# Causal multi-head attention followed by an expert-choice mixture-of-experts layer

A Trainium2 kernel in raw Bass, and a series of changes to it. Each change is traced through the code, then its result is given.

Each engine runs its own instruction stream over one shared list of steps, first `steps()` for attention over 8 batches, then `expert_steps()` for the expert jobs, and explicit semaphores order the engines against each other. In attention, PE forms projections, scores and outputs in PSUM, scalar copies results out and applies `Exp`, vector takes maxima and adds residuals, and Pool masks and forms the low parts of split operands. The expert part gathers chosen rows of `x1`, runs two split-precision matmuls with `Gelu` between them, scales by the gate and scatter-adds into `acc`. A last stage loads each batch of `acc` into one of four `fin` slots, normalises its rows and stores them. Rings indexed by step number hold intermediate results, and counted waits keep a slot from being rewritten early.

## The inputs

The reference program's inputs, by name, type and shape:

~~~text
L0_attn_x: float32 [8, 512, 256]
L0_attn_W_key: float32 [256, 256]
L0_attn_W_query: float32 [256, 256]
L0_attn_W_value: float32 [256, 256]
L0_attn_W_proj: float32 [256, 256]
L0_ffn_router_w: float32 [8, 256]
L0_ffn_w1: float32 [8, 256, 1024]
L0_ffn_b1: float32 [8, 1024]
L0_ffn_w2: float32 [8, 1024, 256]
L0_ffn_b2: float32 [8, 256]
~~~

## The kernel

This version passes the check below. Parts that the changes do not touch are left out, as marked.

~~~python
import numpy as np
import concourse.bass as bass
from concourse import mybir
from contextlib import ExitStack
F32 = mybir.dt.float32
F32R = mybir.dt.float32r
BF16 = mybir.dt.bfloat16
I32 = mybir.dt.int32
U32 = mybir.dt.uint32
ALU = mybir.AluOpType
ACT = mybir.ActivationFunctionType
AX = mybir.AxisListType
P = 128
B, T, C = 8, 512, 256
H, D = 16, 16
E, HID = 8, 1024
CAP = int(T * 2.0 / E) + 1
KC = C // P
TT = T // P
KH = HID // P
PAIRS = H // 2
GROUPS = H // 4
VW = 32
BIG_NEG = -1.0e30
EPS = 1e-5
S_SCALE = float(C) ** -1 * float(D) ** -0.5
O_SCALE = float(C) ** -0.5 * float(C) ** -0.5
K_PARTS = (0, 0, 1, 1, 0, 2)
Q_PARTS = (0, 1, 0, 1, 2, 0)
K_RUNS = ((0, 2, 0, 0), (2, 2, 1, 0), (4, 2, 0, 2))
Q_RUNS = ((0, 2, 0, 1), (2, 2, 0, 1), (4, 1, 2, 0), (5, 1, 0, 0))
KQ = len(K_PARTS) * D
KM = KQ + 3
ST_UNITS = (((0, 0, 0),), ((0, 1, 0), (0, 3, 384)), ((0, 2, 0), (1, 2, 256)), ((1, 0, 0),), ((1, 1, 0), (1, 3, 384)))
UP = len(ST_UNITS)
ST_AT = {(h, kb): (u, c) for u, unit in enumerate(ST_UNITS) for h, kb, c in unit}
N_UNITS = [u for h0 in (0, H // 2) for u in
           [(3, h0 + h, 1) for h in range(8)] + [(2, h0 + h, 1) for h in range(8)] +
           [(1, h0 + h, 2) for h in range(0, 8, 2)] + [(0, h0 + h, 4) for h in range(0, 8, 4)]]
NU = len(N_UNITS)
N_QUARTER = NU // 4
ST_RING, N_RING, PT_RING = 3, 2, 4
STAGES = (
# ... lines 44 to 51 left out
EARLY = 6
ROUNDS = -(-CAP // 8)
ROUND_AT = [(B - 1, 2 + 3 * n) for n in range(13)] + [(B, n) for n in (1, 9, 12, 14)]
AV_PLACES = (4, 5, 6, 7)
BY_ACT = ("qk", "v", "nm", "ot", "x1t")
BY_DVE = ("onorm", "proj", "logit", "pick", "picked")
def steps():
    for i in range(-3, B + 1):
        for g in range(4):
            nat_b, nat_0 = (i + 2, 0) if g == 3 else (i + 1, (g + 1) * N_QUARTER)
            for k in range(10):
                if 0 <= i < B:
                    yield "st", i, (2 * g) * UP + k
                if 0 <= nat_b < B:
                    for n in range(N_QUARTER * k // 10, N_QUARTER * (k + 1) // 10):
                        yield "nat", nat_b, nat_0 + n
                group = i * GROUPS + g - 1
                if k in AV_PLACES and 0 <= group < B * GROUPS:
                    yield "av", group, AV_PLACES.index(k)
                for gg, kk, stage, ahead, n in STAGES:
                    if (gg, kk) == (g, k) and 0 <= i + ahead < B:
                        yield stage, i + ahead, n
                place = 10 * g + k
                if (i, place) == (B - 1, 1):
                    yield "pick", 0, 0
                if (i, place) in ROUND_AT:
                    yield "round", 0, ROUND_AT.index((i, place))
                if (i, place) == (B, 16):
                    yield "picked", 0, 0
                    yield "fetch", 0, 0
def numbers(stages):
    return {x: n for n, x in enumerate(x for x in steps() if x[0] in stages)}
def pick_round(nc, link, pool, best, at, r):
    src, eight = pool[r % 2], slice(8 * r, 8 * r + 8)
    link(nc.vector.max(best[:, eight], src[:, :]))
# ... lines 87 to 89 left out
def attention(nc, ctx, xt_d, x_d, wqkv_d, wp_d, rw_d, x1_d, acc_d, ident, scores, chosen, w1_d, w2_d, ahead):
    def sb(name, shape, dt):
        return ctx.enter_context(nc.sbuf_tensor(name, shape, dt))
    def pb(name, shape, dt=F32):
        return ctx.enter_context(nc.psum_tensor(name, shape, dt))
    def sem(name):
        return ctx.enter_context(nc.semaphore(name))
# ... lines 97 to 143 left out
    best_f = sb("best_f", [early, 8 * ROUNDS], F32)
    base_i = sb("base_i", [P, EARLY], I32)
    w_in = sem("w_in")
    w_split = sem("w_split")
    pool_step = sem("pool_step")
    consts = sem("consts")
    dve_step = sem("dve_step")
# ... lines 151 to 179 left out
    bases = sem("bases")
    part_d = nc.dram_tensor("part_d", [2, 2, 3, D, H, T], BF16).ap()
    act_no, dve_no = numbers(BY_ACT), numbers(BY_DVE)
    block = ctx.enter_context(nc.Block())
    @block.sync
    def _(sp):
        def load_xt(b):
            sp.dma_start(xt[:, :, :], xt_d[:, b * T:(b + 1) * T].rearrange("(k p) n -> p k n", p=P)).then_inc(xt_in, 16)
        load_xt(0)
        sp.dma_start(pt[:, 0, 0:3, :], wqkv_d.rearrange("(k p) n -> p k n", p=P)).then_inc(w_in, 16)
        sp.dma_start(wp[:, :, :], wp_d.rearrange("(k p) n -> p k n", p=P)).then_inc(w_in, 16)
        sp.dma_start(rw[:, :, :], rw_d.rearrange("(k p) n -> p k n", p=P)).then_inc(w_in, 16)
        for stage, b, n in steps():
            if stage == "split" and b + 1 < B:
                sp.wait_ge(x_split, b + 1)
                load_xt(b + 1)
            elif stage == "res":
                if b >= 2:
                    sp.wait_ge(x1_out, 32 * (b - 1))
                    sp.wait_ge(act_ready, act_no[("x1t", b - 2, 1)] + 1)
                sp.dma_start(res[:, b % 2, :, :], x_d[b * T:(b + 1) * T, :].rearrange("(t p) n -> p t n", p=P)).then_inc(res_in[b % 2], 16)
            elif stage == "qk":
                tile, which, half_ = 4 * b + n, n % 2, n // 2
                sp.wait_ge(qk_first, tile + 1)
                sp.wait_ge(qk_rest, tile + 1)
                if b >= 2:
                    sp.wait_ge(stack_in[half_][b % 2], 16 * (len(K_RUNS) + len(Q_RUNS)) * (b // 2))
                for part in range(3):
                    dst = part_d[which, b % 2, part, :, 8 * half_:8 * half_ + 8, :]
                    sp.dma_start(dst.rearrange("d h n -> h d n"), parts[:, tile % 2, part, :]).then_inc(parts_out[tile % 2], 16)
            elif stage == "stack":
                for parity in range(2):
                    sp.wait_ge(parts_out[parity], 48 * (2 * b + n + 1))
                if b >= 2:
                    sp.wait_ge(st_done, ((b - 2) * PAIRS + 4 * (n + 1)) * UP)
                for which, stack, runs in ((0, qst, Q_RUNS), (1, kst, K_RUNS)):
                    for at, count, first, step in runs:
                        src = part_d[which, b % 2, first:first + 1 + step * (count - 1):max(step, 1), :, 8 * n:8 * n + 8, :]
                        if step == 0:
                            src = src.to_broadcast([count, D, 8, T])
                        sp.dma_start(stack[at * D:(at + count) * D, b % 2, 8 * n:8 * n + 8, :],
                                     src.rearrange("i d h n -> i d (h n)")).then_inc(stack_in[n][b % 2], 16)
                if (b, n) == (B - 1, 1):
                    sp.wait_ge(x_split, B)
                    sp.wait_ge(qk_rest, 4 * B)
                    sp.dma_start(ahead["w1_raw"][:, :, :], w1_d[0].rearrange("(k p) n -> p k n", p=P)).then_inc(ahead["w1_in"], 16)
                    sp.dma_start(ahead["w2_raw"][:, :, :], w2_d[0].rearrange("(k p) n -> p k n", p=P)).then_inc(ahead["w2_in"], 16)
            elif stage == "nm":
                sp.wait_ge(act_free, act_no[(stage, b, n)] + 1)
                for at in range(3):
                    sp.dma_start(qst[KQ + at:KQ + at + 1, b % 2, :, :], nmt[at * H:(at + 1) * H, :]).then_inc(rows_in, 16)
            elif stage == "picked":
                sp.wait_ge(best_ready, 1)
                sp.dma_start(chosen["left_f"][0:EARLY, :], best_f[:, P:P + 1]).then_inc(left_in, 16)
                sp.dma_start(chosen["left_gate"][0:EARLY, :], best[:, P:P + 1]).then_inc(left_in, 16)
            elif stage == "x1":
                sp.wait_ge(x1_ready, TT * (b + 1))
                for dst in (x1_d, acc_d):
                    sp.dma_start(dst[b * T:(b + 1) * T, :].rearrange("(t p) n -> p t n", p=P), res[:, b % 2, :, :]).then_inc(x1_out, 16)
        sp.wait_ge(x1_out, 32 * B)
        sp.wait_ge(left_in, 32)
        sp.wait_ge(ahead["w1_in"], 16)
        sp.wait_ge(ahead["w2_in"], 16)
    @block.gpsimd
    def _(pool):
        made = [0]
        def link(ins):
            made[0] += 1
            ins.then_inc(pool_step, 1)
            pool.wait_ge(pool_step, made[0])
        link(nc.gpsimd.memset(ident[:, :], 0.0))
        link(nc.gpsimd.affine_select(out=ident[:, :], in_=ident[:, :], compare_op=ALU.not_equal, fill=1.0, base=0,
                                     pattern=[[-1, P]], channel_multiplier=1))
        nc.gpsimd.tensor_copy(ident_b[:, :], ident[:, :]).then_inc(consts, 1)
        link(nc.gpsimd.memset(tri[:, :, :], 0.0))
        nc.gpsimd.affine_select(out=tri[:, :, :], in_=tri[:, :, :], compare_op=ALU.is_ge, fill=BIG_NEG, base=0,
                                pattern=[[0, 4], [-1, P]], channel_multiplier=1).then_inc(consts, 1)
        link(nc.gpsimd.memset(half[:, :], -0.5))
        two_ones = float(np.array([0x3F803F80], np.uint32).view(np.float32)[0])
        nc.gpsimd.memset(kst[KQ:KM, :, :, :].rearrange("p a h n -> p (a h n)").bitcast(F32), two_ones).then_inc(consts, 1)
        pool.wait_ge(consts, 3)
        link(nc.gpsimd.memset(vaug[:, :, :, :, D:VW], 0.0))
        nc.gpsimd.memset(vaug[:, :, :, :, D:D + 1], 1.0).then_inc(consts, 1)
        nc.gpsimd.iota(base_i[:, :], pattern=[[T, EARLY]], base=0, channel_multiplier=0).then_inc(bases, 1)
        for stage, b, n in steps():
            if stage == "st":
                pool.wait_ge(exp_done, (b * PAIRS * UP) + n + 1)
                pair, u = n // UP, n % UP
                tiles = [c // P for _, _, c in ST_UNITS[u]]
                x = pt[:, (b * PAIRS + pair) % PT_RING, u, :].rearrange("p (j q) -> p j q", q=P)
                x = x[:, tiles[0]:tiles[-1] + 1:max(1, tiles[-1] - tiles[0]), :]
                nc.gpsimd.affine_select(out=x, in_=x, compare_op=ALU.is_ge, fill=0.0, base=0,
                                        pattern=[[0, len(tiles)], [1, P]], channel_multiplier=-1).then_inc(masked, 1)
            elif stage == "qk":
                tile = 4 * b + n
                pool.wait_ge(qk_first, tile + 1)
                pool.wait_ge(act_free, act_no[(stage, b, n)] + 1)
                if tile:
                    pool.wait_ge(qk_rest, tile)
                if tile >= 2:
                    pool.wait_ge(parts_out[tile % 2], 48 * (tile // 2))
                link(nc.gpsimd.tensor_tensor(qk_r[:, :], qk_f[:, tile % 2, :], parts[:, tile % 2, 0, :], ALU.subtract))
                link(nc.gpsimd.tensor_tensor(parts[:, tile % 2, 1, :], qk_f[:, tile % 2, :], parts[:, tile % 2, 0, :], ALU.subtract))
                nc.gpsimd.tensor_tensor(parts[:, tile % 2, 2, :], qk_r[:, :], parts[:, tile % 2, 1, :], ALU.subtract).then_inc(qk_rest, 1)
            elif stage == "split":
                pool.wait_ge(x_hi, b + 1)
                nc.gpsimd.tensor_tensor(xt_lo[:, :, :], xt[:, :, :], xt_hi[:, :, :].bitcast(F32), ALU.subtract).then_inc(x_split, 1)
            elif stage == "x1":
                pool.wait_ge(var_ready, b + 1)
                nc.gpsimd.tensor_tensor(rstd[:, :], ve[:, :], half[:, :], ALU.pow).then_inc(rstd_ready, 1)
            elif stage == "fetch":
                pool.wait_ge(dve_free, dve_no[("picked", 0, 0)] + 1)
                pool.wait_ge(x1_out, 32 * EARLY)
                for q in range(2):
                    for at, j in enumerate(CHUNKS[q]):
                        nc.gpsimd.indirect_dma_start(ahead[f"tok{q}"][:, at, :], None, x1_d[0:EARLY * T, :],
                                                     bass.IndirectOffsetOnAxis(ap=chosen["tok_no"][:, j, 0:1], axis=0)).then_inc(ahead[f"tok_in{q}"], 16)
    @block.scalar
    def _(act):
        for stage, b, n in steps():
            if stage in BY_ACT:
                act.wait_ge(act_ready, act_no[(stage, b, n)] + 1)
            if stage == "st":
                at, slot = b * PAIRS * UP + n, b * PAIRS + n // UP
                act.wait_ge(st_done, at + 1)
                if n % UP == 0 and slot >= PT_RING:
                    act.wait_ge(av_done, (slot - PT_RING) // 2 + 1)
                nc.scalar.activation(pt[:, slot % PT_RING, n % UP, :], st_ps[at % ST_RING][:, :], ACT.Exp,
                                     scale=S_SCALE).then_inc(exp_done, 1)
            elif stage == "split":
                act.wait_ge(xt_in, 16 * (b + 1))
                if b >= 1:
                    act.wait_ge(act_ready, act_no[("v", b - 1, 1)] + 1)
                    act.wait_ge(x_split, b)
                nc.scalar.activation(xt_hi[:, :, :], xt[:, :, :], ACT.Copy).then_inc(x_hi, 1)
            elif stage == "av" and n == 3:
                act.wait_ge(av_done, b + 1)
                if b >= 2:
                    last = ("onorm", (b - 2) // GROUPS, (b - 2) % GROUPS)
                    act.wait_ge(dve_ready, dve_no[last] + 1)
                nc.scalar.activation(av_sb[:, b % 2, :], av_ps[:, :], ACT.Copy).then_inc(av_out, 1)
            elif stage == "qk":
                tile = 4 * b + n
                if tile >= 2:
                    act.wait_ge(qk_rest, tile - 1)
                    act.wait_ge(parts_out[tile % 2], 48 * (tile // 2))
                nc.scalar.activation(parts[:, tile % 2, 0, :], act_ps[:, :], ACT.Copy).then_inc(qk_first, 1)
                nc.scalar.activation(qk_f[:, tile % 2, :], act_ps[:, :], ACT.Copy).then_inc(act_free, 1)
            elif stage == "v":
                if b == 0 and n == 0:
                    act.wait_ge(consts, 4)
                if b >= 3:
                    act.wait_ge(av_done, (b - 2) * GROUPS)
                src = act_ps[:, :].rearrange("p (t h d) -> p t h d", t=2, h=H)
                for t in range(2):
                    ins = nc.scalar.activation(vaug[:, b % 3, 2 * n + t, :, 0:D], src[:, t, :, :], ACT.Copy)
                ins.then_inc(act_free, 1)
            elif stage == "nm":
                if b >= 1:
                    act.wait_ge(rows_in, 48 * b)
                nc.scalar.activation(nmt[:, :], nm_ps[0:3 * H, 0:T], ACT.Copy).then_inc(act_free, 1)
            elif stage == "ot":
                if b >= 1:
                    act.wait_ge(dve_ready, dve_no[("proj", b - 1, 1)] + 1)
                nc.scalar.activation(o_t[:, n, :], act_ps[:, :], ACT.Copy).then_inc(act_free, 1)
            elif stage == "x1t":
                if b >= 1:
                    act.wait_ge(dve_ready, dve_no[("logit", b - 1, 0)] + 1)
                nc.scalar.activation(x1t[:, n, :], act_ps[:, :], ACT.Copy).then_inc(act_free, 1)
            elif stage == "logit":
                act.wait_ge(dve_free, dve_no[(stage, b, n)] + 1)
                if b >= 1:
                    act.wait_ge(scored, b)
                nc.scalar.activation(lge[:, :, :], lg[:, :, :], ACT.Exp).then_inc(lexp, 1)
    @block.vector
    def _(dve):
        made = [0]
        def link(ins):
            made[0] += 1
            ins.then_inc(dve_step, 1)
            dve.wait_ge(dve_step, made[0])
        dve.wait_ge(w_in, 48)
        raw = pt[:, 0, 0:3, :].rearrange("p a n -> p (a n)").rearrange("p (k n) -> p k n", k=KC)
        link(nc.vector.tensor_copy(w_hi[:, :, :], raw))
        nc.vector.tensor_tensor(w_lo[:, :, :], raw, w_hi[:, :, :].bitcast(F32), ALU.subtract).then_inc(w_split, 1)
        for stage, b, n in steps():
            if stage in BY_DVE:
                dve.wait_ge(dve_ready, dve_no[(stage, b, n)] + 1)
            if stage == "nat":
                qb, h0, heads = N_UNITS[n]
                at = b * NU + n
                dve.wait_ge(nat_done, at + 1)
                src = n_ps[at % N_RING][:, 0:heads * (qb + 1) * P].rearrange("p (h k) -> p h k", h=heads)
                nc.vector.tensor_reduce(out=nmax[:, b % 2, qb, h0:h0 + heads], in_=src, axis=AX.X, op=ALU.max, negate=True).then_inc(max_done, 1)
            elif stage == "nmcut":
                dve.wait_ge(max_done, NU * (b + 1))
                if b >= 1:
                    dve.wait_ge(act_ready, act_no[("nm", b - 1, 0)] + 1)
                link(nc.vector.tensor_copy(nm3[:, :, 0, :], nmax[:, b % 2, :, :]))
                link(nc.vector.tensor_tensor(nmax_r[:, :, :], nmax[:, b % 2, :, :], nm3[:, :, 0, :], ALU.subtract))
                link(nc.vector.tensor_copy(nm3[:, :, 1, :], nmax_r[:, :, :]))
                nc.vector.tensor_tensor(nm3[:, :, 2, :], nmax_r[:, :, :], nm3[:, :, 1, :], ALU.subtract).then_inc(nm_parts, 1)
            elif stage == "onorm":
                src = dve_ps[:, :].rearrange("p (t j v) -> p t j v", t=TT, j=4)
                link(nc.vector.reciprocal(rden[:, :, :], src[:, :, :, D]))
                if b >= 1 and n == 0:
                    dve.wait_ge(act_ready, act_no[("ot", b - 1, 1)] + 1)
                dst = o_nat[:, :, 4 * D * n:4 * D * (n + 1)].rearrange("p t (j d) -> p t j d", j=4)
                nc.vector.tensor_tensor(dst, src[:, :, :, 0:D], rden[:, :, :].unsqueeze(3).to_broadcast([P, TT, 4, D]), ALU.mult).then_inc(dve_free, 1)
            elif stage == "proj":
                if n == 0:
                    dve.wait_ge(res_in[b % 2], 16 * (b // 2 + 1))
                rows = res[:, b % 2, 2 * n:2 * n + 2, :].rearrange("p t c -> p (t c)")
                nc.vector.scalar_tensor_tensor(out=rows, in0=dve_ps[:, :], scalar=O_SCALE, in1=rows,
                                               op0=ALU.mult, op1=ALU.add).then_inc(dve_free, 1)
                dve.wait_ge(dve_free, dve_no[(stage, b, n)] + 1)
                for t in (2 * n, 2 * n + 1):
# ... lines 397 to 414 left out
            elif stage == "logit":
                src = dve_ps[:, 0:TT * E].rearrange("p (t e) -> p t e", t=TT)
                link(nc.vector.tensor_reduce(out=lmax[:, :], in_=src, axis=AX.X, op=ALU.max))
                if b >= 1:
                    dve.wait_ge(lexp, b)
                nc.vector.tensor_tensor(lg[:, :, :], src, lmax[:, :].unsqueeze(2).to_broadcast([P, TT, E]), ALU.subtract).then_inc(dve_free, 1)
            elif stage == "pick":
                nc.vector.tensor_copy(row_pool[0][:, :], dve_ps[0:early, :]).then_inc(dve_free, 1)
# ... lines 423 to 427 left out
            elif stage == "picked":
                dve.wait_ge(bases, 1)
                src = dve_ps[:, 0:2 * early].rearrange("p (a b e) -> p a b e", a=2, b=EARLY)
                link(nc.vector.tensor_tensor(chosen["tok_no"][:, 0:EARLY, :], src[:, 0, :, :],
                                             base_i[:, :].unsqueeze(2).to_broadcast([P, EARLY, E]), ALU.add))
                nc.vector.tensor_copy(chosen["gate"][:, 0:EARLY, :], src[:, 1, :, :]).then_inc(dve_free, 1)
            elif stage == "score":
                dve.wait_ge(lexp, b + 1)
                link(nc.vector.tensor_reduce(out=lsum[:, :], in_=lge[:, :, :], axis=AX.X, op=ALU.add))
                link(nc.vector.reciprocal(linv[:, :], lsum[:, :]))
                nc.vector.tensor_tensor(scores[:, :, b, :], lge[:, :, :], linv[:, :].unsqueeze(2).to_broadcast([P, TT, E]), ALU.mult).then_inc(scored, 1)
    @block.tensor
    def _(pe):
        pe.wait_ge(consts, 4)
        pe.wait_ge(w_in, 48)
        pe.wait_ge(w_split, 1)
        for stage, b, n in steps():
            if stage in BY_ACT and act_no[(stage, b, n)]:
                pe.wait_ge(act_free, act_no[(stage, b, n)])
            if stage in BY_DVE and dve_no[(stage, b, n)]:
                pe.wait_ge(dve_free, dve_no[(stage, b, n)])
            if stage == "st":
                at = b * PAIRS * UP + n
                pair, u = n // UP, n % UP
                if n == 0:
                    pe.wait_ge(rows_in, 48 * (b + 1))
                if at >= ST_RING:
                    pe.wait_ge(exp_done, at - ST_RING + 1)
                for hh, kb, c in ST_UNITS[u]:
                    h = 2 * pair + hh
# ... lines 458 to 460 left out
            elif stage == "nat":
                qb, h0, heads = N_UNITS[n]
                at = b * NU + n
                if n % (NU // 2) == 0:
                    pe.wait_ge(stack_in[n // (NU // 2)][b % 2], 16 * (len(K_RUNS) + len(Q_RUNS)) * (b // 2 + 1))
                if at >= N_RING:
                    pe.wait_ge(max_done, at - N_RING + 1)
# ... lines 468 to 478 left out
            elif stage == "av":
                seq, group = b // GROUPS, b % GROUPS
                if n == 0:
# ... lines 482 to 484 left out
                    if group == 0:
                        pe.wait_ge(act_free, act_no[("v", seq, 1)] + 1)
                for j in range(4):
                    h = 4 * group + j
# ... lines 489 to 500 left out
            elif stage == "qk":
                which, half_ = n % 2, n // 2
                pe.wait_ge(x_split, b + 1)
                cols = slice(which * C + half_ * P, which * C + half_ * P + P)
                for at, (w, x) in enumerate(((w_hi, xt_hi), (w_hi, xt_lo), (w_lo, xt_hi))):
                    for k in range(KC):
                        ins = nc.tensor.matmul(act_ps[:, :], w[:, k, cols], x[:, k, :], start=at + k == 0, stop=at == 2 and k == KC - 1)
                ins.then_inc(act_ready, 1)
            elif stage == "v":
                for t in range(2):
                    toks = slice((2 * n + t) * P, (2 * n + t + 1) * P)
                    for at, (w, x) in enumerate(((w_hi, xt_hi), (w_hi, xt_lo), (w_lo, xt_hi))):
                        for k in range(KC):
                            ins = nc.tensor.matmul(act_ps[:, t * C:(t + 1) * C], x[:, k, toks], w[:, k, 2 * C:3 * C],
                                                   start=at + k == 0, stop=at == 2 and k == KC - 1)
                ins.then_inc(act_ready, 1)
            elif stage == "nm":
# ... lines 518 to 524 left out
                    ins = nc.tensor.transpose(act_ps[:, t * P:(t + 1) * P], o_nat[:, t, n * P:(n + 1) * P], ident[:, :])
                ins.then_inc(act_ready, 1)
            elif stage == "proj":
                pe.wait_ge(act_free, act_no[("ot", b, 1)] + 1)
                for t in range(2):
                    toks = slice((2 * n + t) * P, (2 * n + t + 1) * P)
                    for k in range(KC):
# ... lines 532 to 544 left out
            elif stage == "picked":
                pe.wait_ge(best_ready, 1)
                nc.tensor.transpose(dve_ps[:, 0:early], best_f[:, 0:P], ident[0:early, 0:early])
                nc.tensor.transpose(dve_ps[:, early:2 * early], best[:, 0:P], ident[0:early, 0:early]).then_inc(dve_ready, 1)
            elif stage == "logit":
                pe.wait_ge(act_free, act_no[("x1t", b, 1)] + 1)
                for t in range(TT):
                    for k in range(KC):
# ... lines 553 to 555 left out
LEFT = B
CHUNKS = ((0, 1, 2), (3, 4, 5), (6, 7, LEFT))
NC = len(CHUNKS)
LATE = B - EARLY
JOBS = [(0, 0), (0, 1), (1, 0), (1, 1), (0, 2), (1, 2)] + [(e, c) for e in range(2, E - 1) for c in range(NC)]
JOBS += [(E - 1, c) for c in (2, 0, 1)]
NQ = len(JOBS)
H_RING, Y_RING, TOK_RING, G_RING = 3, 2, 3, 3
TURN_AT, FETCH_AT = 6, 7
PICKED_AT = (2, 1)
ROUNDS_IN = (5, 6, 6)
DOWN_AT = (2, 5, 8)
def rows_of(tile):
    return B if tile == LEFT else P
def job(q):
    e, c = JOBS[q]
    return e, CHUNKS[c], sum(rows_of(j) for j in CHUNKS[c])
FIRST_JOB = {e: min(q for q in range(NQ) if JOBS[q][0] == e) for e in range(E)}
LAST_JOB = {e: max(q for q in range(NQ) if JOBS[q][0] == e) for e in range(E)}
FINISH = [((NQ - 2, 0), "load", 6), ((NQ - 2, 1), "load", 7), ((NQ - 2, 4), "norm", 6), ((NQ - 2, 7), "norm", 7),
          ((NQ - 1, 0), "load", 0), ((NQ - 1, 1), "load", 1), ((NQ - 1, 3), "load", 2), ((NQ - 1, 4), "norm", 0),
          ((NQ - 1, 5), "load", 3), ((NQ - 1, 8), "load", 4), ((NQ - 1, 9), "load", 5)]
FINISH += [((NQ - 1, 9), "norm", b) for b in range(1, 6)]
FIN_NO = {b: n for n, b in enumerate(b for _, stage, b in FINISH if stage == "load")}
FIN_RING = 4
def cut_at(stage, e):
    if stage == "cut1":
        return FIRST_JOB[e] - 2, 1
    return max(FIRST_JOB[e] - 2, LAST_JOB[e - 2] + 1 if e >= 2 else 0), 4
# ... lines 585 to 624 left out
ADDS = adds_before()
def experts(nc, ctx, x1_d, acc_d, w1_d, b1_d, w2_d, b2_d, out_d, ident, scores, chosen, ahead):
    def sb(name, shape, dt):
        return ctx.enter_context(nc.sbuf_tensor(name, shape, dt))
    def sem(name):
        return ctx.enter_context(nc.semaphore(name))
# ... lines 631 to 652 left out
    y = sb("y", [P, B + 1, C], F32)
    fin = sb("fin", [P, FIN_RING, TT, C], F32)
    stats2 = sb("stats2", [P, TT, 6], F32)
    mv2 = sb("mv2", [P, FIN_RING, TT, 2], F32)
    ve2 = sb("ve2", [P, FIN_RING, TT], F32)
    nmean = sb("nmean", [P, FIN_RING, TT], F32)
    half2 = sb("half2", [P, TT], F32)
    rstd2 = sb("rstd2", [P, FIN_RING, TT], F32)
    shift2 = sb("shift2", [P, FIN_RING, TT], F32)
    h_ps = [ctx.enter_context(nc.psum_tensor(f"h_ps{n}", [P, T], F32)) for n in range(H_RING)]
    y_ps = [ctx.enter_context(nc.psum_tensor(f"y_ps{n}", [P, T], F32)) for n in range(Y_RING)]
    tp_ps = [ctx.enter_context(nc.psum_tensor(f"tp_ps{n}", [P, T], F32)) for n in range(KC)]
    pick_ps = ctx.enter_context(nc.psum_tensor("pick_ps", [P, T], F32))
# ... lines 666 to 694 left out
    def _(sp):
        def load_w1(e):
            sp.wait_ge(w1_cut, e)
            sp.dma_start(w1_raw[:, :, :], w1_d[e].rearrange("(k p) n -> p k n", p=P)).then_inc(w1_in, 16)
        def load_w2(e):
            sp.wait_ge(w2_cut, e)
            sp.dma_start(w2_raw[:, :, :], w2_d[e].rearrange("(k p) n -> p k n", p=P)).then_inc(w2_in, 16)
        sp.dma_start(b1[:, :, :], b1_d.rearrange("p (e m) -> p e m", e=E)).then_inc(bias_in, 16)
        sp.dma_start(b2[:, :, :], b2_d.rearrange("e c -> (e c)").rearrange("(o n) -> o n", o=1).to_broadcast([P, E * C])).then_inc(bias_in, 16)
        for stage, q, n in expert_steps():
            if stage == "cut1" and q + 1 < E:
                load_w1(q + 1)
            elif stage == "cut2" and q + 1 < E:
                load_w2(q + 1)
            elif stage == "load":
                at = FIN_NO[q]
                sp.wait_ge(added[q], 16 * E)
                sp.wait_ge(added[LEFT], 16 * E)
                if at >= FIN_RING:
                    sp.wait_ge(fin_out[at % FIN_RING], 16 * (at // FIN_RING))
                sp.dma_start(fin[:, at % FIN_RING, :, :], acc_d[q * T:(q + 1) * T, :].rearrange("(t p) n -> p t n", p=P)).then_inc(fin_in[at % FIN_RING], 16)
            elif stage == "picked":
                sp.wait_ge(best_ready, 1)
                sp.dma_start(left_f[EARLY:B, :], best_f[:, P:P + 1]).then_inc(left_in, 16)
                sp.dma_start(left_gate[EARLY:B, :], best[:, P:P + 1]).then_inc(left_in, 16)
        for n in range(FIN_RING):
            sp.wait_ge(fin_out[n], 16 * B // FIN_RING)
    @block.gpsimd
    def _(pool):
        def choice(e, j):
            return left_no[:, e:e + 1] if j == LEFT else tok_no[:, j, e:e + 1]
        def gather(q):
            e, tiles, _ = job(q)
            if q >= TOK_RING:
                pool.wait_ge(tp_done, KC * (q - TOK_RING + 1))
            if LEFT in tiles:
                pool.wait_ge(picked, 2)
            for at, j in enumerate(tiles):
                nc.gpsimd.indirect_dma_start(tok[q % TOK_RING][0:rows_of(j), at, :], None, x1_d[:, :],
                                             bass.IndirectOffsetOnAxis(ap=choice(e, j), axis=0)).then_inc(tok_in[q % TOK_RING], 16)
        nc.gpsimd.iota(base_i[:, :, :], pattern=[[T, LATE], [0, E]], base=EARLY * T, channel_multiplier=0).then_inc(bases, 1)
        nc.gpsimd.iota(lbase_i[:, :], pattern=[[0, E]], base=0, channel_multiplier=T).then_inc(bases, 1)
        nc.gpsimd.memset(half2[:, :], -0.5).then_inc(bases, 1)
        gather(2)
        for stage, q, n in expert_steps():
            if stage == "fetch":
                gather(q)
            elif stage in ("cut1", "cut2") and q:
                raw, hi, lo, top, done = ((w1_raw, w1_hi, w1_lo, w1_top, w1_cut) if stage == "cut1" else
                                          (w2_raw, w2_hi, w2_lo, w2_top, w2_cut))
                pool.wait_ge(top, q + 1)
                nc.gpsimd.tensor_tensor(lo[:, q % 2, :, :], raw[:, :, :], hi[:, q % 2, :, :].bitcast(F32), ALU.subtract).then_inc(done, 1)
            elif stage == "down":
                e, tiles, _ = job(q)
                j = tiles[n]
                pool.wait_ge(y_ready, 3 * q + n + 1)
                for other, count in ADDS[q, j].items():
                    if count:
                        pool.wait_ge(added[other], 16 * count)
                nc.gpsimd.indirect_dma_start(acc_d[:, :], bass.IndirectOffsetOnAxis(ap=choice(e, j), axis=0),
                                             y[0:rows_of(j), j, :], None, compute_op=ALU.add).then_inc(added[j], 16)
            elif stage == "norm":
                at = FIN_NO[q]
                pool.wait_ge(bases, 3)
                pool.wait_ge(fin_var, 2 * (at + 1))
                if at >= FIN_RING:
                    pool.wait_ge(fin_done, TT * (at - FIN_RING + 1))
                nc.gpsimd.tensor_tensor(rstd2[:, at % FIN_RING, :], ve2[:, at % FIN_RING, :], half2[:, :], ALU.pow).then_inc(fin_rstd, 1)
                pool.wait_ge(fin_rstd, 2 * at + 1)
                nc.gpsimd.tensor_tensor(shift2[:, at % FIN_RING, :], nmean[:, at % FIN_RING, :], rstd2[:, at % FIN_RING, :], ALU.mult).then_inc(fin_rstd, 1)
    @block.scalar
    def _(act):
        for stage, q, n in expert_steps():
            if stage == "turn":
                _, _, cols = job(q)
                for k in range(KC):
                    act.wait_ge(tp_done, KC * q + k + 1)
                    if q >= TOK_RING:
                        act.wait_ge(h_done, KH * (q - TOK_RING + 1))
                    nc.scalar.activation(tt_hi[:, q % TOK_RING, k, 0:cols], tp_ps[k][:, 0:cols], ACT.Copy).then_inc(tp_hi, 1)
            elif stage == "up":
                e, _, cols = job(q)
                at = KH * q + n
                if at == 0:
                    act.wait_ge(bias_in, 32)
                act.wait_ge(h_done, at + 1)
                if at >= G_RING:
                    act.wait_ge(g_lo, at - G_RING + 1)
                nc.scalar.activation(g[:, at % G_RING, 0:cols], h_ps[at % H_RING][:, 0:cols], ACT.Gelu,
                                     bias=b1[:, e, n:n + 1]).then_inc(g_done, 1)
                if q >= 2 and n == 0:
                    act.wait_ge(y_done, 3 * (q - 1))
                act.wait_ge(g_done, at + 1)
                nc.scalar.activation(h_hi[:, q % 2, n, 0:cols], g[:, at % G_RING, 0:cols], ACT.Copy).then_inc(g_hi, 1)
            elif stage in ("cut1", "cut2"):
                raw, hi, came, done = (w1_raw, w1_hi, w1_in, w1_top) if stage == "cut1" else (w2_raw, w2_hi, w2_in, w2_top)
                if q >= 2 and stage == "cut1":
                    act.wait_ge(h_done, KH * (LAST_JOB[q - 2] + 1))
                elif q >= 2:
                    act.wait_ge(y_done, 3 * (LAST_JOB[q - 2] + 1))
                act.wait_ge(came, 16 * (q + 1))
                nc.scalar.activation(hi[:, q % 2, :, :], raw[:, :, :], ACT.Copy).then_inc(done, 1)
        for b, at in FIN_NO.items():
            act.wait_ge(fin_rstd, 2 * (at + 1))
            for t in range(TT):
                row = fin[:, at % FIN_RING, t, :]
                nc.scalar.activation(row, row, ACT.Identity, bias=shift2[:, at % FIN_RING, t:t + 1],
                                     scale=rstd2[:, at % FIN_RING, t:t + 1]).then_inc(fin_done, 1)
            act.wait_ge(fin_done, TT * (at + 1))
            act.dma_start(out_d[b * T:(b + 1) * T, :].rearrange("(t p) n -> p t n", p=P), fin[:, at % FIN_RING, :, :]).then_inc(fin_out[at % FIN_RING], 16)
    @block.vector
    def _(dve):
        made = [0]
        def link(ins):
            made[0] += 1
            ins.then_inc(dve_step2, 1)
            dve.wait_ge(dve_step2, made[0])
        for stage, q, n in expert_steps():
            if stage == "turn":
                _, _, cols = job(q)
                for k in range(KC):
                    dve.wait_ge(tp_hi, KC * q + k + 1)
                    nc.vector.tensor_tensor(tt_lo[:, q % TOK_RING, k, 0:cols], tp_ps[k][:, 0:cols],
                                            tt_hi[:, q % TOK_RING, k, 0:cols].bitcast(F32), ALU.subtract).then_inc(tp_lo, 1)
            elif stage == "round":
                if n == 0:
# ... lines 821 to 834 left out
            elif stage == "up":
# ... lines 836 to 840 left out
                nc.vector.tensor_tensor(h_lo[:, q % 2, n, 0:cols], g[:, at % G_RING, 0:cols],
                                        h_hi[:, q % 2, n, 0:cols].bitcast(F32), ALU.subtract).then_inc(g_lo, 1)
            elif stage == "down":
                e, tiles, _ = job(q)
# ... lines 845 to 853 left out
                by = left_gate[:, e:e + 1] if j == LEFT else gate[:, j, e:e + 1]
                nc.vector.tensor_scalar(y[0:rows, j, :], y[0:rows, j, :], by, None, ALU.mult).then_inc(y_ready, 1)
            elif stage in ("cut1", "cut2") and q == 0:
                raw, hi, lo, top, done = ((w1_raw, w1_hi, w1_lo, w1_top, w1_cut) if stage == "cut1" else
                                          (w2_raw, w2_hi, w2_lo, w2_top, w2_cut))
                dve.wait_ge(top, 1)
                nc.vector.tensor_tensor(lo[:, 0, :, :], raw[:, :, :], hi[:, 0, :, :].bitcast(F32), ALU.subtract).then_inc(done, 1)
            elif stage == "norm":
                at = FIN_NO[q]
                dve.wait_ge(fin_in[at % FIN_RING], 16 * (at // FIN_RING + 1))
                if at >= FIN_RING:
                    dve.wait_ge(fin_rstd, 2 * (at - FIN_RING + 1))
                for t in range(TT):
                    nc.vector.bn_stats(stats2[:, t, :], fin[:, at % FIN_RING, t, :]).then_inc(fin_step, 1)
                dve.wait_ge(fin_step, 2 * TT * at + TT)
                for t in range(TT):
                    nc.vector.bn_aggr(mv2[:, at % FIN_RING, t, :], stats2[:, t, :]).then_inc(fin_step, 1)
                dve.wait_ge(fin_step, 2 * TT * (at + 1))
                nc.vector.tensor_scalar_add(ve2[:, at % FIN_RING, :], mv2[:, at % FIN_RING, :, 1], EPS).then_inc(fin_var, 1)
                nc.vector.tensor_scalar_mul(nmean[:, at % FIN_RING, :], mv2[:, at % FIN_RING, :, 0], -1.0).then_inc(fin_var, 1)
    @block.tensor
    def _(pe):
        for stage, q, n in expert_steps():
            e, tiles, cols = job(q) if stage in ("turn", "up", "down") else (0, (), 0)
            if stage == "turn":
                pe.wait_ge(tok_in[q % TOK_RING], 48 * (q // TOK_RING + 1))
                for k in range(KC):
                    if q:
                        pe.wait_ge(tp_lo, KC * (q - 1) + k + 1)
                    for at, j in enumerate(tiles):
                        rows = rows_of(j)
                        ins = nc.tensor.transpose(tp_ps[k][:, at * P:at * P + rows], tok[q % TOK_RING][0:rows, at, k * P:(k + 1) * P],
                                                  ident[0:rows, 0:rows])
                    ins.then_inc(tp_done, 1)
            elif stage == "rows":
                for t in range(TT):
                    ins = nc.tensor.transpose(pick_ps[0:late, t * P:(t + 1) * P], scores[:, t, EARLY:B, :].rearrange("p b e -> p (b e)"),
                                              ident[:, :])
                ins.then_inc(rows_ready, 1)
            elif stage == "picked":
                pe.wait_ge(best_ready, 1)
                nc.tensor.transpose(pick_ps[:, 0:late], best_f[:, 0:P], ident[0:late, 0:late])
                nc.tensor.transpose(pick_ps[:, late:2 * late], best[:, 0:P], ident[0:late, 0:late]).then_inc(best_t, 1)
            elif stage == "up":
                at = KH * q + n
                if n == 0:
                    pe.wait_ge(tp_hi, KC * (q + 1))
                    pe.wait_ge(tp_lo, KC * (q + 1))
                    pe.wait_ge(w1_cut, e + 1)
                if at >= H_RING:
                    pe.wait_ge(g_done, at - H_RING + 1)
                units = slice(n * P, (n + 1) * P)
                terms = [(w, x, k) for w, x in ((w1_hi, tt_hi), (w1_hi, tt_lo), (w1_lo, tt_hi)) for k in range(KC)]
                for i, (w, x, k) in enumerate(terms):
                    ins = nc.tensor.matmul(h_ps[at % H_RING][:, 0:cols], w[:, e % 2, k, units], x[:, q % TOK_RING, k, 0:cols],
                                           start=i == 0, stop=i == len(terms) - 1)
                ins.then_inc(h_done, 1)
            elif stage == "down":
                at, rows = 3 * q + n, rows_of(tiles[n])
                if n == 0:
                    pe.wait_ge(g_hi, KH * (q + 1))
                    pe.wait_ge(g_lo, KH * (q + 1))
                    pe.wait_ge(w2_cut, e + 1)
                if at >= Y_RING:
                    pe.wait_ge(y_out, at - Y_RING + 1)
                toks = slice(n * P, n * P + rows)
                terms = [(x, w, m) for m in range(KH) for x, w in ((h_hi, w2_hi), (h_lo, w2_hi), (h_hi, w2_lo))]
                for i, (x, w, m) in enumerate(terms):
                    ins = nc.tensor.matmul(y_ps[at % Y_RING][0:rows, 0:C], x[:, q % 2, m, toks], w[:, e % 2, m, :],
                                           start=i == 0, stop=i == len(terms) - 1)
                ins.then_inc(y_done, 1)
def build(nc, xt_d, x_d, wqkv_d, wp_d, rw_d, w1_d, b1_d, w2_d, b2_d, out_d):
    x1_d = nc.dram_tensor("x1", [B * T, C], F32).ap()
    acc_d = nc.dram_tensor("acc", [B * T, C], F32).ap()
    with ExitStack() as both:
        def sb(name, shape, dt):
            return both.enter_context(nc.sbuf_tensor(name, shape, dt))
# ... lines 931 to 938 left out
        ahead = {
# ... lines 940 to 943 left out
            "w1_in": both.enter_context(nc.semaphore("w1_in")),
            "w2_in": both.enter_context(nc.semaphore("w2_in")),
            "tok_in0": both.enter_context(nc.semaphore("tok_in0")),
            "tok_in1": both.enter_context(nc.semaphore("tok_in1")),
# ... lines 948 to 952 left out
def kernel(L0_attn_x, L0_attn_W_key, L0_attn_W_query, L0_attn_W_value, L0_attn_W_proj,
# ... lines 954 to 971 left out
    args = [nc.dram_tensor(n, a.shape, mybir.dt.from_np(a.dtype), kind="ExternalInput").ap() for n, a in arrays.items()]
    out = nc.dram_tensor("out_0", (B * T, C), F32, kind="ExternalOutput").ap()
# ... lines 974 to 977 left out
~~~

## The check

Each version is built for the chip and then run in the instruction-level simulator with its race detector on. The run must end, and the outputs must be finite and agree with the reference within bounds. A version can fail by a data race (a PSUM bank conflict among them), a semaphore race, a deadlock, NaN or inf, wrong values, a read of memory that it has not written, or a refusal by the build. The simulator fills memory that was never written with NaN and refuses most reads of bytes that still belong to an earlier tile.

## Change 1, to the kernel above

~~~diff
--- before.py
+++ after.py
@@ -861,8 +861,6 @@
             elif stage == "norm":
                 at = FIN_NO[q]
                 dve.wait_ge(fin_in[at % FIN_RING], 16 * (at // FIN_RING + 1))
-                if at >= FIN_RING:
-                    dve.wait_ge(fin_rstd, 2 * (at - FIN_RING + 1))
                 for t in range(TT):
                     nc.vector.bn_stats(stats2[:, t, :], fin[:, at % FIN_RING, t, :]).then_inc(fin_step, 1)
                 dve.wait_ge(fin_step, 2 * TT * at + TT)
~~~

The change removes the vector engine's wait on `fin_rstd` before a `norm` step that reuses a ring slot. Two things are to be checked: whether the remaining wait on `fin_in` passes only after Pool has read `ve2` and `nmean` of the slot's previous use, and whether `stats2` and `mv2` are rewritten only after every earlier read of them has finished.

Norm positions `at` run from 0 to 7, so slots 0 to 3 are reused by `at` 4 to 7. For `at` = 4 the remaining wait asks `fin_in[0]` for 32. The second 16 comes from a load that sync issues once `fin_out[0]` has reached 16, and only scalar's store of `at` 0 brings it there. Scalar issues this store behind `act.wait_ge(fin_rstd, 2 * (at + 1))`, a count of 2. Pool adds one when the `pow` that reads `ve2` completes and one when the product that reads `nmean` completes. Both reads are over before vector passes. For `at` 5, 6 and 7 the counts are 4, 6 and 8.

`stats2` has one copy, read by four `bn_aggr`. Vector waits for `fin_step` at `2 * TT * (at + 1)`, all eight increments of the trip, before the next trip's `bn_stats`.

`mv2` is last read by the two ops that raise `fin_var`. Pool waits for `2 * (at + 1)` of those before its `pow`, so the chain through `fin_rstd`, `fin_out` and `fin_in` puts these reads before the slot's next `bn_aggr`.

Verdict: it passes the check.

Result: the version passed the check.

## Change 2, to the kernel above

~~~diff
--- before.py
+++ after.py
@@ -274,16 +274,21 @@
                 tile = 4 * b + n
                 pool.wait_ge(qk_first, tile + 1)
                 pool.wait_ge(act_free, act_no[(stage, b, n)] + 1)
-                if tile:
-                    pool.wait_ge(qk_rest, tile)
-                if tile >= 2:
-                    pool.wait_ge(parts_out[tile % 2], 48 * (tile // 2))
+                pool.wait_ge(qk_rest, tile)
+                pool.wait_ge(parts_out[tile % 2], 48 * (tile // 2))
                 link(nc.gpsimd.tensor_tensor(qk_r[:, :], qk_f[:, tile % 2, :], parts[:, tile % 2, 0, :], ALU.subtract))
                 link(nc.gpsimd.tensor_tensor(parts[:, tile % 2, 1, :], qk_f[:, tile % 2, :], parts[:, tile % 2, 0, :], ALU.subtract))
                 nc.gpsimd.tensor_tensor(parts[:, tile % 2, 2, :], qk_r[:, :], parts[:, tile % 2, 1, :], ALU.subtract).then_inc(qk_rest, 1)
             elif stage == "split":
                 pool.wait_ge(x_hi, b + 1)
                 nc.gpsimd.tensor_tensor(xt_lo[:, :, :], xt[:, :, :], xt_hi[:, :, :].bitcast(F32), ALU.subtract).then_inc(x_split, 1)
+                if b == 0:
+                    link(nc.gpsimd.memset(vaug[:, :, :, :, D:VW], 0.0))
+                    nc.gpsimd.memset(vaug[:, :, :, :, D:D + 1], 1.0).then_inc(consts, 1)
+                    pool.wait_ge(consts, 3)
+                    two_ones = float(np.array([0x3F803F80], np.uint32).view(np.float32)[0])
+                    nc.gpsimd.memset(kst[KQ:KM, :, :, :].rearrange("p a h n -> p (a h n)").bitcast(F32), two_ones).then_inc(consts, 1)
+                    pool.wait_ge(consts, 4)
             elif stage == "x1":
                 pool.wait_ge(var_ready, b + 1)
                 nc.gpsimd.tensor_tensor(rstd[:, :], ve[:, :], half[:, :], ALU.pow).then_inc(rstd_ready, 1)
~~~

The change makes Pool's early `qk` waits unconditional and adds, after the first `split`, memsets of `vaug` and `kst[KQ:KM]` with increments and waits on `consts`. Two things are to be checked: whether every read of these `vaug` and `kst` bytes is ordered against the added memsets, and whether waits on `qk_rest` and `parts_out` with a count of zero pass at once.

After the first `split`, Pool goes on to the `qk` subtractions that raise `qk_rest`. Sync waits on `qk_rest` before it stores the parts, `parts_out` gates the stacks, and `stack_in` gates PE's `nat` of batch 0, ahead of every `st` and `av`. The reads come behind the added memsets.

Tile 0 waits for `qk_rest` at 0, and tiles 0 and 1 wait for `parts_out` at `48 * (tile // 2)`, which is 0. A semaphore is never below 0, so these pass at once.

The fault is between two writes. The last memset of setup is `nc.gpsimd.memset(vaug[:, :, :, :, D:D + 1], 1.0).then_inc(consts, 1)`, the fourth `consts` increment. Setup's `pool.wait_ge(consts, 3)` stands before it, and of the two `vaug` memsets `link` covered only the zero one. The first `split` waits for `x_hi`, and scalar's first `split` waits only for `xt_in`. The added zero memset covers columns `D:VW`, column `D` included, with no wait on the earlier write; `pool.wait_ge(consts, 4)` comes later. By the Trainium skill's GPSIMD page each core takes its own partitions of both in turn, so a chip would not be harmed; the race detector refuses the pair.

Verdict: it fails with a data race.

Result: the version failed with a data race.

~~~text
RaceCondition: Single-core race (core 0)
WRITE(vaug) without proper synchronization with prior op WRITE(vaug) which is Pool instruction #14, but this WRITE is only synchronized with Pool instructions through #13.
Prior Instruction I-517 :  PL Memset wait:S[pool_step]>=5 out=[dt.float32@vaug_set+16:[[6144, 128], [32, 192]]] mode=Const constant=1065353216  update:S[consts]++1
Current Instruction I-521 :  PL Memset out=[dt.float32@vaug_set+16:[[6144, 128], [32, 192], [1, 16]]] mode=Const constant=0  update:S[pool_step]++1
~~~

## Change 3, to the kernel above

~~~diff
--- before.py
+++ after.py
@@ -144,6 +144,7 @@
     best_f = sb("best_f", [early, 8 * ROUNDS], F32)
     base_i = sb("base_i", [P, EARLY], I32)
     w_in = sem("w_in")
+    wp_in = sem("wp_in")
     w_split = sem("w_split")
     pool_step = sem("pool_step")
     consts = sem("consts")
@@ -180,15 +181,19 @@
     bases = sem("bases")
     part_d = nc.dram_tensor("part_d", [2, 2, 3, D, H, T], BF16).ap()
     act_no, dve_no = numbers(BY_ACT), numbers(BY_DVE)
+    def act_banks(stage, b):
+        return ST_RING if stage in ("qk", "v") and b == 0 else 1
+    def act_bank(stage, b, n):
+        return st_ps[act_no[(stage, b, n)] % ST_RING] if act_banks(stage, b) > 1 else act_ps
     block = ctx.enter_context(nc.Block())
     @block.sync
     def _(sp):
         def load_xt(b):
             sp.dma_start(xt[:, :, :], xt_d[:, b * T:(b + 1) * T].rearrange("(k p) n -> p k n", p=P)).then_inc(xt_in, 16)
+        sp.dma_start(pt[:, 0, 0:3, :], wqkv_d.rearrange("(k p) n -> p k n", p=P)).then_inc(w_in, 16)
         load_xt(0)
-        sp.dma_start(pt[:, 0, 0:3, :], wqkv_d.rearrange("(k p) n -> p k n", p=P)).then_inc(w_in, 16)
-        sp.dma_start(wp[:, :, :], wp_d.rearrange("(k p) n -> p k n", p=P)).then_inc(w_in, 16)
-        sp.dma_start(rw[:, :, :], rw_d.rearrange("(k p) n -> p k n", p=P)).then_inc(w_in, 16)
+        sp.dma_start(wp[:, :, :], wp_d.rearrange("(k p) n -> p k n", p=P)).then_inc(wp_in, 16)
+        sp.dma_start(rw[:, :, :], rw_d.rearrange("(k p) n -> p k n", p=P)).then_inc(wp_in, 16)
         for stage, b, n in steps():
             if stage == "split" and b + 1 < B:
                 sp.wait_ge(x_split, b + 1)
@@ -323,14 +328,15 @@
                 if tile >= 2:
                     act.wait_ge(qk_rest, tile - 1)
                     act.wait_ge(parts_out[tile % 2], 48 * (tile // 2))
-                nc.scalar.activation(parts[:, tile % 2, 0, :], act_ps[:, :], ACT.Copy).then_inc(qk_first, 1)
-                nc.scalar.activation(qk_f[:, tile % 2, :], act_ps[:, :], ACT.Copy).then_inc(act_free, 1)
+                bank = act_bank(stage, b, n)
+                nc.scalar.activation(parts[:, tile % 2, 0, :], bank[:, :], ACT.Copy).then_inc(qk_first, 1)
+                nc.scalar.activation(qk_f[:, tile % 2, :], bank[:, :], ACT.Copy).then_inc(act_free, 1)
             elif stage == "v":
                 if b == 0 and n == 0:
                     act.wait_ge(consts, 4)
                 if b >= 3:
                     act.wait_ge(av_done, (b - 2) * GROUPS)
-                src = act_ps[:, :].rearrange("p (t h d) -> p t h d", t=2, h=H)
+                src = act_bank(stage, b, n)[:, :].rearrange("p (t h d) -> p t h d", t=2, h=H)
                 for t in range(2):
                     ins = nc.scalar.activation(vaug[:, b % 3, 2 * n + t, :, 0:D], src[:, t, :, :], ACT.Copy)
                 ins.then_inc(act_free, 1)
@@ -358,7 +364,7 @@
             made[0] += 1
             ins.then_inc(dve_step, 1)
             dve.wait_ge(dve_step, made[0])
-        dve.wait_ge(w_in, 48)
+        dve.wait_ge(w_in, 16)
         raw = pt[:, 0, 0:3, :].rearrange("p a n -> p (a n)").rearrange("p (k n) -> p k n", k=KC)
         link(nc.vector.tensor_copy(w_hi[:, :, :], raw))
         nc.vector.tensor_tensor(w_lo[:, :, :], raw, w_hi[:, :, :].bitcast(F32), ALU.subtract).then_inc(w_split, 1)
@@ -438,17 +444,17 @@
                 nc.vector.tensor_tensor(scores[:, :, b, :], lge[:, :, :], linv[:, :].unsqueeze(2).to_broadcast([P, TT, E]), ALU.mult).then_inc(scored, 1)
     @block.tensor
     def _(pe):
-        pe.wait_ge(consts, 4)
-        pe.wait_ge(w_in, 48)
         pe.wait_ge(w_split, 1)
         for stage, b, n in steps():
-            if stage in BY_ACT and act_no[(stage, b, n)]:
-                pe.wait_ge(act_free, act_no[(stage, b, n)])
+            if stage in BY_ACT and act_no[(stage, b, n)] >= act_banks(stage, b):
+                pe.wait_ge(act_free, act_no[(stage, b, n)] - act_banks(stage, b) + 1)
             if stage in BY_DVE and dve_no[(stage, b, n)]:
                 pe.wait_ge(dve_free, dve_no[(stage, b, n)])
             if stage == "st":
                 at = b * PAIRS * UP + n
                 pair, u = n // UP, n % UP
+                if b == 0 and n == 0:
+                    pe.wait_ge(consts, 3)
                 if n == 0:
                     pe.wait_ge(rows_in, 48 * (b + 1))
                 if at >= ST_RING:
@@ -461,6 +467,8 @@
             elif stage == "nat":
                 qb, h0, heads = N_UNITS[n]
                 at = b * NU + n
+                if b == 0 and n == 0:
+                    pe.wait_ge(consts, 2)
                 if n % (NU // 2) == 0:
                     pe.wait_ge(stack_in[n // (NU // 2)][b % 2], 16 * (len(K_RUNS) + len(Q_RUNS)) * (b // 2 + 1))
                 if at >= N_RING:
@@ -504,14 +512,14 @@
                 cols = slice(which * C + half_ * P, which * C + half_ * P + P)
                 for at, (w, x) in enumerate(((w_hi, xt_hi), (w_hi, xt_lo), (w_lo, xt_hi))):
                     for k in range(KC):
-                        ins = nc.tensor.matmul(act_ps[:, :], w[:, k, cols], x[:, k, :], start=at + k == 0, stop=at == 2 and k == KC - 1)
+                        ins = nc.tensor.matmul(act_bank(stage, b, n)[:, :], w[:, k, cols], x[:, k, :], start=at + k == 0, stop=at == 2 and k == KC - 1)
                 ins.then_inc(act_ready, 1)
             elif stage == "v":
                 for t in range(2):
                     toks = slice((2 * n + t) * P, (2 * n + t + 1) * P)
                     for at, (w, x) in enumerate(((w_hi, xt_hi), (w_hi, xt_lo), (w_lo, xt_hi))):
                         for k in range(KC):
-                            ins = nc.tensor.matmul(act_ps[:, t * C:(t + 1) * C], x[:, k, toks], w[:, k, 2 * C:3 * C],
+                            ins = nc.tensor.matmul(act_bank(stage, b, n)[:, t * C:(t + 1) * C], x[:, k, toks], w[:, k, 2 * C:3 * C],
                                                    start=at + k == 0, stop=at == 2 and k == KC - 1)
                 ins.then_inc(act_ready, 1)
             elif stage == "nm":
@@ -525,6 +533,8 @@
                     ins = nc.tensor.transpose(act_ps[:, t * P:(t + 1) * P], o_nat[:, t, n * P:(n + 1) * P], ident[:, :])
                 ins.then_inc(act_ready, 1)
             elif stage == "proj":
+                if b == 0 and n == 0:
+                    pe.wait_ge(wp_in, 32)
                 pe.wait_ge(act_free, act_no[("ot", b, 1)] + 1)
                 for t in range(2):
                     toks = slice((2 * n + t) * P, (2 * n + t + 1) * P)
~~~

The change rotates batch 0's `qk` and `v` results through the `st_ps` banks and replaces PE's start-up waits with later, narrower ones. Two things are to be checked: whether each `st_ps` bank has been read by scalar before PE writes it again, the first `st` units included, and whether every PE read of the constants, `wp` and `rw` follows a wait that covers its write.

`act_free` rises once per `BY_ACT` step. For batch 0's `qk` and `v`, step `a` uses bank `a % 3` and PE waits for `act_free` at `a - 2`, so step `a - 3`, the bank's last possible user, has been read. The first three `st` units have no `exp_done` wait. Before them PE passes batch 1's first `qk`, which round -1's `nat` of batch 1 needs. There `act_banks` is 1, so PE waits for every earlier step. That `qk` needs `x_split` at 2, behind scalar's second `split`, which waits for `act_no[("v", b - 1, 1)] + 1`. So batch 0's `v` stands earlier, as do its `qk` tiles.

Pool raises `consts` for `ident_b`, `tri`, `kst` and `vaug`, in that order. PE's `qk` and `v` read only the split weights and `xt`, under `w_split` and `x_split`. The first `nat` waits for 2, the first `st` for 3. `nat` yields the maxima that later fill `qst[KQ:KM]`, so it does not need the `kst` rows under the third count. `ident`, linked before `ident_b`, is read by transposes that come after the first `nat`. `av` waits for `act_free` of `v`, and scalar's first `v` waits for `consts` at 4. `wp_in` at 32 counts both loads before the first `proj`; `logit` comes after it through `x1t`.

Verdict: it passes the check.

Result: the version passed the check.
